# Edge-mask step constants, and ScalarE activation-table preloading on the fast path

A Trainium2 kernel in raw Bass, reviewed for correctness before it was run.

## The reference

~~~python
import numpy as np
import jax
import jax.numpy as jnp
def _softmax(x, axis=-1):
    return jax.nn.softmax(x, axis=axis)
def _gelu(x):
    return jax.nn.gelu(x, approximate=True)
def _silu(x):
    return jax.nn.silu(x)
def _sigmoid(x):
    return jax.nn.sigmoid(x)
def _layernorm(x, axis=-1, eps=1e-05):
    m = jnp.mean(x, axis=axis, keepdims=True)
    v = jnp.var(x, axis=axis, keepdims=True)
    return (x - m) / jnp.sqrt(v + eps)
def _scatter_add(tgt, idx, src, axis=0):
    return tgt.at[idx].add(src)
def _segment_sum(src, seg, n):
    return jax.ops.segment_sum(src, seg, n)
kernel_name = 'mk_adj_preln_d2_adj_r2_26a72e'
def setup_inputs(seed: int=0):
    np.random.seed(seed)
    _w = jnp.asarray
    def _rec_inputs():
        import jax
        import jax.numpy as jnp
        _gk = jax.random.key(seed)
        x = -0.000929 + 1 * jax.random.normal(jax.random.fold_in(_gk, 1), (8192, 128), jnp.float32)
        _a = jax.random.bernoulli(jax.random.fold_in(_gk, 2), 0.00195312, (8192, 8192))
        _a = jnp.logical_or(_a, jnp.swapaxes(_a, -1, -2))
        _a = jnp.logical_or(_a, jnp.eye(8192, dtype=bool))
        adj = _a.astype(jnp.int32)
        return (x, adj)
    x, adj = _rec_inputs()
    def _L0_gnn_setup():
        import jax, jax.numpy as jnp
        import numpy as np
        N = 4096
        IN = 128
        OUT = 128
        THR = 0.0001
        ALPHA = 0.2
        NEG = -1000000000.0
        key = jax.random.key(seed)
        k1, k2, k3, k4 = jax.random.split(key, 4)
        inp = jax.random.normal(k1, (N, IN), jnp.float32)
        W = jax.random.normal(k2, (IN, OUT), jnp.float32) * (1.414 * np.sqrt(2.0 / (IN + OUT)))
        a = jax.random.normal(k3, (2 * OUT, 1), jnp.float32) * (1.414 * np.sqrt(2.0 / (2 * OUT + 1)))
        adj = jax.random.randint(k4, (N, N), 0, 2, jnp.int32)
        return {'input': inp, 'W': W, 'a': a, 'adj': adj, 'M': N}
    _L0_gnn_all = _L0_gnn_setup()
    _L0_gnn_in = {k: v for k, v in _L0_gnn_all.items() if k in ('W', 'a')}
    del _L0_gnn_all
    def _L1_gnn_setup():
        import jax, jax.numpy as jnp
        import numpy as np
        ALPHA = 0.2
        NEG_INF = -9000000000000000.0
        key = jax.random.key(seed)
        k1, k2, k3, k4 = jax.random.split(key, 4)
        N, F_IN, F_OUT = (4096, 128, 128)
        h = jax.random.normal(k1, (N, F_IN), dtype=jnp.float32)
        adj = jax.random.randint(k2, (N, N), 0, 2, dtype=jnp.int32)
        W = jax.random.normal(k3, (F_IN, F_OUT), dtype=jnp.float32) * (1.414 / np.sqrt(F_IN))
        a = jax.random.normal(k4, (2 * F_OUT, 1), dtype=jnp.float32) * (1.414 / np.sqrt(2 * F_OUT))
        return {'h': h, 'adj': adj, 'W': W, 'a': a}
    _L1_gnn_all = _L1_gnn_setup()
    _L1_gnn_in = {k: v for k, v in _L1_gnn_all.items() if k in ('W', 'a')}
    del _L1_gnn_all
    return {'x': x, 'adj': adj, 'L0_gnn_W': _L0_gnn_in['W'], 'L0_gnn_a': _L0_gnn_in['a'], 'L1_gnn_W': _L1_gnn_in['W'], 'L1_gnn_a': _L1_gnn_in['a']}
def reference(x, adj, L0_gnn_W, L0_gnn_a, L1_gnn_W, L1_gnn_a):
    import jax
    import jax.numpy as jnp
    def _L0_gnn_ref(input, W, a, adj, M):
        import jax, jax.numpy as jnp
        import numpy as np
        N = 4096
        IN = 128
        OUT = 128
        THR = 0.0001
        ALPHA = 0.2
        NEG = -1000000000.0
        h = input @ W
        a_src = a[:OUT, 0]
        a_dst = a[OUT:, 0]
        e = jax.nn.leaky_relu((h[:M] @ a_src)[:, None] + (h @ a_dst)[None, :], negative_slope=ALPHA)
        valid = (adj[:M] > 0) & (h.sum(axis=1) != 0)[None, :]
        att = jax.nn.softmax(jnp.where(valid, e, NEG), axis=1)
        att = jnp.where(valid, att, 0.0)
        L = valid.sum(axis=1).astype(h.dtype)
        top = att.max(axis=1)
        attention = jnp.where(att >= THR, att, 0.0) * L[:, None]
        attention = jnp.where((top > THR)[:, None], attention, 0.0)
        h_prime = attention @ h
        return jax.nn.elu(h[:M] + h_prime)
    def _L1_gnn_ref(h, adj, W, a):
        import jax, jax.numpy as jnp
        import numpy as np
        ALPHA = 0.2
        NEG_INF = -9000000000000000.0
        Wh = h @ W
        F_out = W.shape[1]
        e_src = Wh @ a[:F_out, 0]
        e_dst = Wh @ a[F_out:, 0]
        e = jax.nn.leaky_relu(e_src[:, None] + e_dst[None, :], negative_slope=ALPHA)
        attention = jax.nn.softmax(jnp.where(adj > 0, e, NEG_INF), axis=1)
        h_prime = attention @ Wh
        return h_prime
    h = jnp.maximum(_layernorm(x, axis=-1), 0.0)
    x = x + _L0_gnn_ref(h, L0_gnn_W, L0_gnn_a, adj, 8192)
    h = jnp.maximum(_layernorm(x, axis=-1), 0.0)
    x = x + _L1_gnn_ref(h, adj, L1_gnn_W, L1_gnn_a)
    return x
_drawn_inputs = setup_inputs
def setup_inputs(seed=0):
    import zlib
    import numpy as np
    out = dict(_drawn_inputs(seed))
    spreads = {}
    factors = {'L1_gnn_a': 8.0}
    for name, (base, spread) in spreads.items():
        noise = np.random.default_rng([zlib.crc32(name.encode()), seed]).standard_normal(out[name].shape)
        drawn = base * np.exp(spread * noise) if base else spread * noise
        out[name] = jnp.asarray(drawn.astype(out[name].dtype))
    for name, factor in factors.items():
        out[name] = (out[name] * factor).astype(out[name].dtype)
    return out
~~~

## The kernel before

This version passed the check below.

Parts that the change does not touch are left out, as marked.

~~~python
from contextlib import ExitStack
import concourse.bass as bass
from concourse import mybir
ALU = mybir.AluOpType
ACT = mybir.ActivationFunctionType
AX = mybir.AxisListType
F32 = mybir.dt.float32
BF16 = mybir.dt.bfloat16
U8 = mybir.dt.uint8
U16 = mybir.dt.uint16
I32 = mybir.dt.int32
N = 8192
F = 128
P = 128
T = N // P
FZ = F + 1
HZ = F + 3
ALPHA = 0.2
THR = 1e-4
EPS = 1e-5
CH = 2048
NC = N // CH
SLOTS = 2
BP = P // 4
ADJS = 3
ACCS = 3
UJ = 8
U = T // UJ
UC = U // NC
Q = 16
QT = T // Q
QN = QT * P
XP = 8
XQ = 4
UN = 6
LEAD = 4
LOOPS = (T - LEAD) // UN
G = 8
GW = G * P
NG = T // G
BK = 4
HALVES = 2
COLS = 2
LC = N // BK // COLS
CT = T // COLS
SBT = 8
SUBS = CT // SBT
NSUB = T // SBT
PIECES = HALVES * BK * BK
ORDER = [3, 0, 1, 2, 4, 5, 6, 7]
KEPT = COLS * ORDER[0]
PASSES = list(range(NG * COLS)) + [KEPT + 1] + [COLS * g + c for g in ORDER[1:] for c in range(COLS)]
NA = 6
ER = 5
RING = 4
FOLDS = 8
CB = CH // P
STEEP = 200.0
FAST_SPREAD = 85.0
SHIFT = 30.0
MARGIN = 0.01
SMALL = 1e-30
NEVER = 1e30
def kernel_program(nc, x, adj, W0, a0, W1, a1, out):
    ctx = ExitStack()
    def sb(name, shape, dt=F32):
        return ctx.enter_context(nc.sbuf_tensor(name, shape, dt))
    def ps(name, cols):
        return ctx.enter_context(nc.psum_tensor(name, [P, cols], F32))
    sems = {}
    def sem(name):
        if name not in sems:
            sems[name] = ctx.enter_context(nc.semaphore(name))
        return sems[name]
    with ctx:
        arena = sb("arena", [P, 5 * N])
        def part(start, size):
            return arena[:, start:start + size]
        d_row = part(0, N)
# ... lines 80 to 84 left out
        h_all = sb("h_all", [P, T, HZ])
        half_step = sb("half_step", [P, 1])
        piece_rows = sb("piece_rows", [P, T * BK * COLS], I32)
        ident = sb("ident", [P, P])
        ones = sb("ones", [P, P])
        one_each = sb("one_each", [P, BP])
        a_three = sb("a_three", [P, 3])
        a_threes = [a_three, sb("a_three1", [P, 3])]
        W_exts = [sb(f"W_ext{i}", [P, F + 4]) for i in range(2)]
        WT = sb("WT", [P, P])[:]
# ... lines 95 to 97 left out
                                              ("mean", "var", "std", "rstd", "tmp", "invalid")]
        extremes = sb("extremes", [P, 3])[:]
        extreme = sb("extreme", [P, 1])
        extreme_diag = sb("extreme_diag", [P, 3])
        z_sums = sb("z_sums", [P, XP])
        z_sum_all = sb("z_sum_all", [P, 1])[:]
        verdict = sb("verdict", [P, 1])
        sd_next = sb("sd_next", [P, T, 3])
        rows_of = sb("rows_of", [P, BK, P])
        cnt = [sb(f"cnt{i}", [P, BK, G, COLS]) for i in range(2)]
        quarter_counts = sb("quarter_counts", [P, BK, G])
        inv = sb("inv", [P, G])
        fl = sb("fl", [P, G])
        mean_row = sb("mean_row", [P, F])
        sd_col = sb("sd_col", [P, T, 3])
        D_col = sb("D_col", [P, T])
        rho_col = sb("rho_col", [P, T])
        r_col = sb("r_col", [P, T])
        low_exp = sb("low_exp", [P, 2])
        at_risk = sb("at_risk", [P, T])
        path = sb("path", [P, 1], I32)
        lin = sb("lin", [P, T])
        top = sb("top", [P, 1])
        low = sb("low", [P, 1])
        base = sb("base", [P, 1])
        exp_bias = sb("exp_bias", [P, 3])
        flag = sb("flag", [P, 3])
        z_part = sb("z_part", [P, SLOTS, NC])
        cnt_part = sb("cnt_part", [P, SLOTS, NC])
        v_part = sb("v_part", [P, NC])
        v_top = sb("v_top", [P, 4])
        neg_m = sb("neg_m", [P, SLOTS])
        z_sum = sb("z_sum", [P, UN])
        n_edges = sb("n_edges", [P, UN])
        theta = sb("theta", [P, UN])
        scale = sb("scale", [P, UN])
        empty = sb("empty", [P, UN])
        x_res = rows_of[:, 0:ACCS, :]
        h_res = st[:].rearrange("p t k -> p (t k)").rearrange("p (b f) -> p b f", f=F)
        y = rows_of[:, ACCS, :]
        y_exp = WT
        rest = r_rows[:]
        x_out = piece_rows[:, 0:ACCS * F].bitcast(F32).rearrange("p (b f) -> p b f", f=F)
# ... lines 141 to 146 left out
        x_mid = nc.dram_tensor("x_mid", [N, F], F32, kind="Internal").ap()
        h_mid = nc.dram_tensor("h_mid", [N, F], F32, kind="Internal").ap()
        r_mid = nc.dram_tensor("r_mid", [1, N], F32, kind="Internal").ap()
        h1_mid = nc.dram_tensor("h1_mid", [NG - 1, P, GW], F32, kind="Internal").ap()
        d_mid = nc.dram_tensor("d_mid", [1, N], F32, kind="Internal").ap()
        edgesT = nc.dram_tensor("edgesT", [SUBS, P, SBT * GW], U8, kind="Internal").ap()
        packs = [part(h * CT * P, CT * P) for h in range(HALVES)]
        pack_bytes = [w.bitcast(U8).rearrange("p (a w k) -> p k a w", a=BK, k=BK) for w in packs]
        pack_words = [w.rearrange("p (a m j) -> p m a j", a=BK, j=BP) for w in packs]
        edges = part(2 * N, ER * SBT * GW // 4)
        edge_words = edges.rearrange("p (s b h i) -> p s h b i", s=ER, b=SBT, h=HALVES)
        edge_bytes = edges.bitcast(U8).rearrange("p (s b n k) -> p s b k n", s=ER, b=SBT, k=BK)
        edge_blocks = edges.bitcast(U8).rearrange("p (s w) -> p s w", s=ER)
        adj_in = [part(4 * N - (NA - i) * LC, LC).bitcast(I32) for i in range(NA)]
        assert 2 * N + ER * SBT * GW // 4 <= 4 * N - NA * LC
        adj_in_loaded = [sem(f"adj_in_loaded{i}") for i in range(NA)]
        masked = sem("masked")
        turned = sem("edges_turned")
# ... lines 165 to 233 left out
        TP = T // XP
# ... lines 235 to 256 left out
        def acc_tile(g, k):
            b = bank(g % 2 * (G // 2) + k // 2)
            return b[:, k % 2 * 256:k % 2 * 256 + FZ]
        def sums_of(g):
            four = bank(g % 2 * (G // 2), G // 2).rearrange("p (k c) -> p k c", c=256)
            return four[:, :, F]
# ... lines 263 to 266 left out
            r = r_ps if g == 0 else r_row[:, row * GW:(row + 1) * GW]
            return r.rearrange("p (k n) -> p k n", k=BK)
        def piece(n):
            g, c = divmod(PASSES[n // PIECES], COLS)
            r = n % PIECES
            h, k, a = r // (BK * BK), r // BK % BK, r % BK
            return g, c, h, k, a
        def load_piece(pool, n):
            g, c, h, k, a = piece(n)
            if n >= NA:
                pool.wait_ge(masked, n - NA + 1)
            column = ((g * G + 2 * k + h) * BK + a) * COLS + c
            pool.indirect_dma_start(adj_in[n % NA], None, adj_pieces,
                                    bass.IndirectOffsetOnAxis(ap=piece_rows[:, column:column + 1], axis=0))\
                .then_inc(adj_in_loaded[n % NA], 16)
        def mask_piece(act, n):
            g, c, h, k, a = piece(n)
            act.wait_ge(adj_in_loaded[n % NA], 16 * (n // NA + 1))
            if n >= PIECES and k == 0 and a == 0:
                act.wait_ge(turned, turn_number(n // PIECES - 1, h, SUBS - 1))
            into = cnt[g % 2][:, a, 2 * k + h, c:c + 1] if n < NG * COLS * PIECES else None
            nc.scalar.activation(pack_bytes[h][:, k, a], adj_in[n % NA], ACT.Sign, bias=half_step[:, 0:1], scale=STEEP,
                                 accum_out=into).then_inc(masked, 1)
        def turn_number(turn, h, s):
            return turn * HALVES * SUBS + h * SUBS + s + 1
        def place(turn, s):
            return (turn if turn < NG * COLS else turn + 1) * SUBS + s
        def slot(place):
            return place % ER
        def turn_edges(dve, turn, h, s):
            at = place(turn, s)
            if s == 0:
                dve.wait_ge(masked, turn * PIECES + (h + 1) * BK * BK)
            if at // SUBS in (KEPT + 1, KEPT + 2):
                dve.wait_ge(edges_stored, 16 * SUBS)
            nc.vector.transpose(edge_words[:, slot(at), h],
                                pack_words[h][:, s * SBT:(s + 1) * SBT])\
                .then_inc(turned, 1)
        def pool_fast(pool):
            steps = [0]
            def step(ins):
                steps[0] += 1
                ins.then_inc(index_made, 1)
# ... lines 310 to 391 left out
            sp.wait_ge(h1_stored, 16 * (NG - 1))
            sp.wait_ge(hr_ready, NG)
            sp.wait_ge(summed, NG * T)
            for i in range(NG - 1):
                sp.dma_start(h_all[:, part_of(1, i), 0:F], h1_mid[i].rearrange("p (t f) -> p t f", f=F))\
                    .then_inc(h1_loaded, 16)
            store_x(NG - 1)
            store_r(1)
            load_r(2, slice(0, N))
            sp.wait_ge(x_stored, 16 * NG)
            sp.wait_ge(z_turned[1], NG)
            for g in range(NG):
                load_residual(g)
                if g >= 1:
                    store_out(g - 1)
            store_out(NG - 1)
            sp.wait_ge(out_stored, 16 * BK * NG)
        def scalar_fast(act):
            def deviation(layer, no, c):
                act.wait_ge(var_ready[layer], no + 1)
                nc.scalar.activation(std[:, c], var[:, c], ACT.Sqrt).then_inc(std_ready[layer], 1)
            def keep_first_zT(i):
                act.wait_ge(z_turned[0], i + 1)
                if i >= 2:
                    act.wait_ge(h_done[0], 2 * (i - 1))
                nc.scalar.activation(zTs[i % 2], zT_ps(0, i), ACT.Relu).then_inc(zT_ready[0], 1)
            def keep_zT(i):
                act.wait_ge(z_turned[1], i + 1)
                nc.scalar.activation(yy, zT_ps(1, i), ACT.Relu, accum_out=z_sums[:, i:i + 1])\
                    .then_inc(zT_ready[1], 1)
            def keep_h(i):
                if i < NG - 1:
                    act.wait_ge(x_stored, 16 * (i + 1))
                for half in range(2):
                    act.wait_ge(h_done[1], 2 * i + half + 1)
                    ps = h_ps(1, i, half)
                    nc.scalar.activation(sd_next[:, half_of(i, half), :], ps[:, :, F:F + 3], ACT.Identity)\
                        .then_inc(sd_kept, 1)
                    into = tiles(ye)[:, half * TP // 2:(half + 1) * TP // 2, :] if i < NG - 1 \
                        else h_all[:, half_of(i, half), 0:F]
                    nc.scalar.activation(into, ps[:, :, 0:F], ACT.Identity).then_inc(h_kept[1], 1)
            def elu(g):
                act.wait_ge(acc_read, g + 1)
                if g >= 1:
                    act.wait_ge(h1_stored, 16 * g)
                nc.scalar.activation(ye, yy, ACT.Relu, scale=-1.0).then_inc(y_neg_ready, 1)
                act.wait_ge(y_neg_ready, g + 1)
                nc.scalar.activation(ye, ye, ACT.Exp, scale=-1.0).then_inc(y_exp_ready, 1)
            def make_hr(g):
                act.wait_ge(h_folded, g + 1)
                if g >= 1:
                    act.wait_ge(acc_read, g)
                for t in range(G):
                    b = g * G + t
                    last = nc.scalar.activation(tiles(hr)[:, t, :], h_all[:, b, 0:F], ACT.Identity,
                                                scale=D_inv[:, b:b + 1])
                last.then_inc(hr_ready, 1)
            def exps(layer):
                d = sds[layer][:, :, 1]
                act.wait_ge(lin_ready, layer + 1)
                nc.scalar.activation(r_col[:], lin[:], ACT.Exp, scale=ALPHA - 1.0).then_inc(r_ready, 1)
                nc.scalar.activation(D_col[:], d, ACT.Exp, scale=ALPHA, bias=exp_bias[:, 0:1])
                nc.scalar.activation(rho_col[:], d, ACT.Exp, scale=1.0 - ALPHA, bias=exp_bias[:, 1:2])\
                    .then_inc(exps_ready, 1)
                if layer == 0:
                    nc.scalar.activation(D_inv[:], d, ACT.Exp, scale=-ALPHA, bias=exp_bias[:, 2:3])
                    nc.scalar.activation(low_exp[:, 0:1], low[:], ACT.Exp, scale=ALPHA, bias=exp_bias[:, 0:1])
                    nc.scalar.activation(low_exp[:, 1:2], low[:], ACT.Exp, scale=1.0 - ALPHA, bias=exp_bias[:, 1:2])
            zT_at = {3: 0, 4: 1, 7: 2, 8: 3}
            for i in range(XP):
                load_x(act, i, 1)
            act.wait_ge(set_up, 1)
            deviation(0, 0, slice(0, T // 2))
            for i in range(PIECES):
                if i == 6:
                    deviation(0, 1, slice(T // 2, T))
                if i in zT_at:
                    keep_first_zT(zT_at[i])
                if i == PIECES - 2:
                    exps(0)
                mask_piece(act, i)
            for s in range(1, NG * COLS + 1):
                for i in range(PIECES):
                    if s % COLS == 0 and i == 8:
                        make_hr(s // COLS - 1)
                    if s % COLS == 0 and s >= 4 and i == 18:
                        deviation(1, s // COLS - 2, part_of(1, s // COLS - 2))
                    if s % COLS == 0 and s >= 4 and i == 29:
                        keep_zT(s // COLS - 2)
                    mask_piece(act, s * PIECES + i)
                    if s % COLS == 0 and s >= 4 and i == PIECES - 1:
                        keep_h(s // COLS - 2)
                    if s % COLS == 1 and s >= 3 and i == BK * BK:
                        elu((s - 3) // COLS)
            elu(NG - 1)
            deviation(1, NG - 1, part_of(1, NG - 1))
            keep_zT(NG - 1)
            keep_h(NG - 1)
            exps(1)
            for n in range((NG * COLS + 1) * PIECES, len(PASSES) * PIECES):
                mask_piece(act, n)
        def tensor_fast(pe):
            def join_counts(g):
                pe.wait_ge(quartered, g + 1)
                for a in range(BK):
                    last = nc.tensor.matmul(counts_at(g), rows_of[:, a, :], quarter_counts[:, a, :],
                                            start=False, stop=(a == BK - 1), skip_group_check=True)
                last.then_inc(counted, 1)
            def turn_W(layer):
                pe.wait_ge(w_loaded[layer], 48)
                if layer == 1:
                    pe.wait_ge(WT_ready, 1)
                nc.tensor.transpose(bank(6)[:, 0:P], W_exts[layer][:, 0:F], ident[:]).then_inc(W_turned, 1)
            def join_Wa(layer):
                pe.wait_ge(WT_ready, layer + 1)
                if layer == 1:
                    pe.wait_ge(W_ext_ready, 1)
                nc.tensor.matmul(bank(7)[:, 0:3], WT, a_threes[layer][:], start=True, stop=True).then_inc(Wa_done, 1)
# ... lines 510 to 528 left out
            def spread(layer):
                pe.wait_ge(extremes_ready, layer + 1)
                nc.tensor.transpose(spread_ps[0:3, 0:P], extremes, ident[:]).then_inc(extremes_turned, 1)
                pe.wait_ge(extreme_ready, layer + 1)
                nc.tensor.matmul(spread_ps[:, P:P + 3], ones[0:3, :], extreme_diag[0:3, :], start=True, stop=True)\
                    .then_inc(extreme_spread, 1)
                pe.wait_ge(diag_ready, layer + 1)
                for i in range(2):
                    c = slice(i * 512, (i + 1) * 512)
                    last = nc.tensor.matmul(r_ps[:, c], ones[:], r_diag[:, c], start=True, stop=True)
                last.then_inc(r_spread, 1)
                nc.tensor.transpose(rT_ps[0:T, 0:P], r_col[:], ident[:]).then_inc(r_turned, 1)
            def sum_tiles(layer, g):
                for j in range(T):
# ... lines 543 to 560 left out
                    elif g == 0 and j == 8:
# ... lines 562 to 564 left out
                        pe.wait_ge(risk_ready, 1)
                        nc.tensor.matmul(risk_ps[:, 0:1], ones[:], flag[:, 0:1], start=True, stop=True)\
                            .then_inc(risk_spread, 1)
            pe.wait_ge(ident_made, 2)
# ... lines 569 to 587 left out
        def vector_fast(dve):
# ... lines 589 to 629 left out
            def keep_zT(i):
                dve.wait_ge(z_turned[0], i + 1)
                if i >= 2:
                    dve.wait_ge(h_done[0], 2 * (i - 1))
                nc.vector.tensor_scalar(zTs[i % 2], zT_ps(0, i), 0.0, None, ALU.max).then_inc(zT_ready[0], 1)
            def keep_h(i):
                for half in range(2):
                    dve.wait_ge(h_done[0], 2 * i + half + 1)
                    nc.vector.tensor_copy(h_all[:, half_of(i, half), :], h_ps(0, i, half)).then_inc(h_kept[0], 1)
            def extreme_values(layer):
# ... lines 640 to 644 left out
                else:
                    dve.wait_ge(sd_kept, 2 * NG)
                nc.vector.tensor_reduce(extremes[:, 0:1], d, AX.X, ALU.max)
                if layer == 0:
                    nc.vector.tensor_scalar(invalid[:], sd[:, :, 2], 0.0, None, ALU.is_equal)
# ... lines 650 to 652 left out
                nc.vector.tensor_scalar(extremes[:, 1:2], extremes[:, 1:2], -1.0, None, ALU.mult)
                nc.vector.tensor_reduce(extremes[:, 2:3], invalid[:], AX.X, ALU.max).then_inc(extremes_ready, 1)
                dve.wait_ge(extremes_turned, layer + 1)
                link(nc.vector.tensor_reduce(extreme[0:3, :], spread_ps[0:3, 0:P], AX.X, ALU.max))
                nc.vector.tensor_scalar(extreme_diag[0:3, :], ident[0:3, 0:3], extreme[0:3, 0:1], None, ALU.mult)\
                    .then_inc(extreme_ready, 1)
# ... lines 659 to 664 left out
                if layer == 0:
                    nc.vector.tensor_scalar(exp_bias[:, 2:3], top[:], ALPHA, -SHIFT, ALU.mult, ALU.add)
                nc.vector.tensor_scalar(lin[:], sd[:, :, 0], top[:, 0:1], 0.0, ALU.add, ALU.max)\
                    .then_inc(lin_ready, 1)
            def diagonals(layer):
# ... lines 670 to 680 left out
            def judge(layer):
                link(nc.vector.tensor_tensor(flag[:, 2:3], top[:], low[:], ALU.subtract))
                link(nc.vector.tensor_scalar(flag[:, 2:3], flag[:, 2:3], FAST_SPREAD, None, ALU.is_gt))
                if layer == 0:
                    link(nc.vector.tensor_tensor(verdict[:], flag[:, 2:3], flag[:, 1:2], ALU.max))
                else:
                    link(nc.vector.tensor_tensor(flag[:, 2:3], flag[:, 2:3], flag[:, 1:2], ALU.max))
                    link(nc.vector.tensor_tensor(verdict[:], verdict[:], flag[:, 2:3], ALU.max))
                    dve.wait_ge(risk_spread, 1)
                    link(nc.vector.tensor_scalar(flag[:, 1:2], risk_ps[:, 0:1], 0.0, None, ALU.is_gt))
                    link(nc.vector.tensor_tensor(verdict[:], verdict[:], flag[:, 1:2], ALU.max))
                    nc.vector.tensor_copy(path[:], verdict[:])
            def fold(layer, i):
                D = D_col[:].rearrange("p (t o) -> p t o", o=1)
                if i == 0:
                    nc.vector.tensor_copy(h_all[:, :, F:FZ], D)
                c = slice(i * T // FOLDS, (i + 1) * T // FOLDS)
                nc.vector.tensor_tensor(h_all[:, c, 0:F], h_all[:, c, 0:F], D[:, c].to_broadcast([P, T // FOLDS, F]),
                                        ALU.mult).then_inc(h_folded, 1)
            def scales(g):
                mine = slice(g * G, (g + 1) * G)
                nc.vector.tensor_scalar(fl[:], r_col[:, mine], low_exp[:, 1:2], low_exp[:, 0:1], ALU.max, ALU.mult)
                dve.wait_ge(summed, (g + 1) * T)
                link(nc.vector.tensor_scalar(inv[:], sums_of(g), SMALL, 2.0, ALU.max, ALU.mult))
                nc.vector.scalar_tensor_tensor(at_risk[:, mine], sums_of(g), THR * 1.001, fl[:], ALU.mult, ALU.is_gt)
                link(nc.vector.reciprocal(inv[:], inv[:]))
                dve.wait_ge(counted, g + 1)
                link(nc.vector.scalar_tensor_tensor(inv[:], counts_at(g), float(N), inv[:], ALU.add, ALU.mult))
                dve.wait_ge(hr_ready, g + 1)
                if g >= 1:
                    dve.wait_ge(h_done[1], 2 * g)
            def scaled(g, k):
                cols = slice(k * F, (k + 1) * F)
                return nc.vector.scalar_tensor_tensor(yy[:, cols], acc_tile(g, k)[:, 0:F], inv[:, k:k + 1],
                                                      hr[:, cols], ALU.mult, ALU.add)
            def finish_0(g, step):
                if step == 0:
                    scales(g)
                elif step == 1:
                    for k in range(G // 2):
                        scaled(g, k)
                elif step == 2:
                    for k in range(G // 2, G):
                        last = scaled(g, k)
                    last.then_inc(acc_read, 1)
                elif step == 3:
                    dve.wait_ge(y_exp_ready, g + 1)
                    link(nc.vector.scalar_tensor_tensor(ye, ye, -1.0, yy, ALU.add, ALU.max))
                elif step == 4:
                    dve.wait_ge(xr_loaded, 16 * BK * (g + 1))
# ... lines 731 to 741 left out
            def finish_1(g):
                dve.wait_ge(summed, (NG + g + 1) * T)
                nc.vector.tensor_scalar(fl[:], sums_of(g), 0.0, None, ALU.is_le)
                link(nc.vector.tensor_scalar(inv[:], sums_of(g), SMALL, None, ALU.max))
                link(nc.vector.reciprocal(inv[:], inv[:]))
                dve.wait_ge(res_loaded, (g + 1) * 16)
                for k in range(G):
# ... lines 749 to 754 left out
                for k in range(G):
                    cols = slice(k * F, (k + 1) * F)
                    last = nc.vector.scalar_tensor_tensor(xo[:, cols], acc_tile(g, k)[:, 0:F], inv[:, k:k + 1],
                                                          xr[:, cols], ALU.mult, ALU.add)
                last.then_inc(acc_read, 1)
            def form_tiles(layer, g, between):
                for j in range(T):
# ... lines 762 to 768 left out
                    if m >= RING:
                        dve.wait_ge(summed, m - RING + 1)
                    nc.vector.scalar_tensor_tensor(wTs[m % RING].rearrange("p (k n) -> p k n", k=BK), r_of(layer, g),
                                                   rho_col[:, j:j + 1], edge_bytes[:, slot(m // SBT), j % SBT],
                                                   ALU.max, ALU.mult).then_inc(formed, 1)
                    between(j)
            def fold_next(layer, g, j):
                if g == 0 and j % (T // FOLDS) == 0 and j < T - T // FOLDS:
                    fold(layer, j // (T // FOLDS) + 1)
            def turn_next(layer, g, j):
                chunk = (layer * NG + g) * COLS + j // CT + 1
                turn = chunk if layer == 0 else chunk - 1
                if j % CT in turn_at and chunk != NG * COLS and turn < len(PASSES):
                    h, s = turn_at[j % CT]
                    at = place(turn, s)
                    if at >= ER:
                        dve.wait_ge(formed, (at - ER + 1) * SBT)
                    turn_edges(dve, turn, h, s)
            turn_at = {15: (0, 0), 17: (0, 1), 19: (0, 2), 24: (0, 3), 25: (1, 0), 27: (1, 1), 29: (1, 2), 31: (1, 3)}
            turn_late = {1: (1, 1), 3: (1, 2), 5: (1, 3)}
            finish_at = {5: 0, 7: 1, 9: 2, 34: 3, 36: 4, 37: 5, 44: 6, 45: 7, 46: 8}
            nc.vector.memset(half_step[:], -STEEP / 2)
            nc.vector.memset(a_threes[0][:, 2:3], 1.0)
            nc.vector.memset(a_threes[1][:, 2:3], 1.0)
            nc.vector.memset(ones[:], 1.0).then_inc(set_up, 1)
            link(nc.vector.memset(rows_of[:], 0.0))
            dve.wait_ge(ident_made, 2)
            link(nc.vector.tensor_reduce(one_each[:], ident[:].rearrange("p (b i) -> p i b", b=BK), AX.X, ALU.add))
            for a in range(BK):
                nc.vector.tensor_copy(rows_of[:, a, a * BP:(a + 1) * BP], one_each[:])
            keep_WT(0)
            for i in range(XP // 2):
                last = first_statistics(i)
            link(last)
            variance(0, slice(0, T // 2))
            first_statistics(4)
            inverse(0, 0, slice(0, T // 2))
            normalise(0, 0, x_part(0), x_part(0))
            normalise(0, 1, x_part(1), x_part(1))
            keep_WT(1)
            first_statistics(5)
            first_statistics(6)
            link(first_statistics(7))
# ... lines 812 to 866 left out
            for g in range(NG):
                if g == 1:
                    dve.wait_ge(r_loaded[2], 16)
                def between(j):
# ... lines 871 to 873 left out
                    if g == 0 and j == 2:
                        nc.vector.tensor_reduce(flag[:, 0:1], at_risk[:], AX.X, ALU.max).then_inc(risk_ready, 1)
                        link(nc.vector.tensor_reduce(z_sum_all, z_sums[:], AX.X, ALU.add))
                        nc.vector.tensor_scalar(mean_cols, ones[:], z_sum_all, 1.0 / N, ALU.mult, ALU.mult)\
                            .then_inc(mean_ready, 1)
                    if g == 0 and j == 12:
# ... lines 880 to 904 left out
        def general_prepare(layer, x_in, W_in, a_in):
# ... lines 906 to 917 left out
            WT = part(at, P)
# ... lines 919 to 963 left out
            TQ = T // XQ
# ... lines 965 to 981 left out
            def vector_rows(dve):
# ... lines 983 to 1027 left out
                d = sd_col[:, :, 1]
                nc.vector.tensor_reduce(extremes[:, 0:1], d, AX.X, ALU.max)
                if first:
                    nc.vector.tensor_scalar(invalid, sd_col[:, :, 2], 0.0, None, ALU.is_equal)
# ... lines 1032 to 1034 left out
                nc.vector.tensor_scalar(extremes[:, 1:2], extremes[:, 1:2], -1.0, None, ALU.mult)
                nc.vector.tensor_reduce(extremes[:, 2:3], invalid, AX.X, ALU.max).then_inc(extremes_ready, 1)
                nc.vector.scalar_tensor_tensor(d_valid, invalid, -NEVER, d, ALU.mult, ALU.add)\
                    .then_inc(d_valid_ready, 1)
                wait(dve, extremes_turned, 1, 1)
                link(nc.vector.tensor_reduce(extreme[0:3, :], ps_a[0:3, 0:P], AX.X, ALU.max))
                nc.vector.tensor_scalar(extreme_diag[0:3, :], ident[0:3, 0:3], extreme[0:3, 0:1], None, ALU.mult)\
                    .then_inc(extreme_ready, 1)
# ... lines 1043 to 1048 left out
                if not first:
                    wait(dve, hnT_ready, Q, Q)
                    link(nc.vector.tensor_reduce(hn_sum, hn_sums, AX.X, ALU.add))
                    nc.vector.tensor_scalar(mean_cols, ones[:], hn_sum, 1.0 / N, ALU.mult, ALU.mult)\
                        .then_inc(mean_ready, 1)
                    dve.wait_ge(mean_done, 1)
                    nc.vector.tensor_copy(mean_row[:], hn_ps[0][:, 0:F])
            def scalar_rows(act):
                def deviation(i):
                    c = slice(i * TQ, (i + 1) * TQ)
                    wait(act, var_ready, XQ, i + 1)
                    nc.scalar.activation(std[:, c], var[:, c], ACT.Sqrt).then_inc(std_ready, 1)
                def keep(q):
                    tiles = slice(q * QT, (q + 1) * QT)
# ... lines 1063 to 1077 left out
            def tensor_rows(pe):
# ... lines 1079 to 1105 left out
                wait(pe, extreme_ready, 1, 1)
                nc.tensor.matmul(ps_b[:, 0:3], ones[0:3, :], extreme_diag[0:3, :], start=True, stop=True)\
                    .then_inc(extreme_spread, 1)
                wait(pe, d_valid_ready, 1, 1)
# ... lines 1110 to 1117 left out
        def general_path(layer, x_in, x_to):
# ... lines 1119 to 1122 left out
            LK = 2 * NC
# ... lines 1124 to 1145 left out
            SHIFT_LINKS = 4
            TILE_LINKS = SHIFT_LINKS + (3 if first else 1)
            FINISH_LINKS = 3
            RES = 32 if first else 16
# ... lines 1150 to 1201 left out
            def scalar_rows(act):
# ... lines 1203 to 1208 left out
                def step(it, st):
                    for c in range(NC):
                        for u in range(c * UC, (c + 1) * UC):
                            move_unit(it, st, u)
                        if first and c == 1 and runs(st, 2):
                            wait(act, acc_read, it, 1, st - 1)
                            wait(act, rest_link, it, 2, (st - 3) * 2 + 1)
                            nc.scalar.activation(y_exp[:], y[:], ACT.Relu, scale=-1.0).then_inc(y_neg_ready, 1)
                            wait(act, y_neg_ready, it, 1, st - 1)
                            nc.scalar.activation(y_exp[:], y_exp[:], ACT.Exp, scale=-1.0).then_inc(y_exp_ready, 1)
                    if runs(st, 0):
                        wait(act, m_ready, it, 1, st + 1)
                        for c in range(NC):
                            w = weights[st % SLOTS][:, chunk(c)]
                            wait(act, lrelu_done, it, NC, st * NC + c + 1)
                            nc.scalar.activation(w, w, ACT.Exp, bias=neg_m[:, st % SLOTS:st % SLOTS + 1])\
                                .then_inc(e_ready, 1)
                steps(act, step)
# ... lines 1227 to 1259 left out
            def vector_rows(dve):
# ... lines 1261 to 1267 left out
                def probe(it, st, c):
# ... lines 1269 to 1273 left out
                    wait(dve, adj_used, it, LK, st * LK + c + 1)
                    nc.vector.tensor_reduce(v_part[:, c:c + 1], w, AX.X, ALU.max).then_inc(probe_link, 1)
                    wait(dve, probe_link, it, NC, st * NC + c + 1)
                    nc.vector.tensor_scalar(w, w, 0.0, None, ALU.is_gt, ALU.add,
                                            accum_out=cnt_part[:, st % SLOTS, c:c + 1]).then_inc(probed, 1)
                def shift(it, st):
                    wait(dve, probed, it, NC, (st + 1) * NC)
                    tlink(nc.vector.tensor_reduce(v_top[:, 0:1], v_part[:], AX.X, ALU.max), it, st, 1)
                    tlink(nc.vector.tensor_scalar(v_top[:, 1:2], v_top[:, 0:1], base[:, 0:1], None, ALU.add),
                          it, st, 2)
                    tlink(nc.vector.tensor_tensor(v_top[:, 2:3], v_top[:, 1:2],
                                                  sd_col[:, bass.ds(it * UN + st, 1), 0], ALU.add), it, st, 3)
                    tlink(nc.vector.scalar_tensor_tensor(v_top[:, 3:4], v_top[:, 2:3], ALPHA, v_top[:, 2:3],
                                                         ALU.mult, ALU.max), it, st, 4)
                    nc.vector.tensor_scalar(neg_m[:, st % SLOTS:st % SLOTS + 1], v_top[:, 3:4], -1.0, -MARGIN,
                                            ALU.mult, ALU.add).then_inc(m_ready, 1)
                def lrelu(it, st, c):
# ... lines 1291 to 1293 left out
                    wait(dve, lrelu_link, it, NC, st * NC + c + 1)
                    nc.vector.scalar_tensor_tensor(w, w, ALPHA, w, ALU.mult, ALU.max).then_inc(lrelu_done, 1)
                def mask(it, st, c):
                    w = weights[st % SLOTS][:, chunk(c)]
                    wait_adj(dve, it, st, NC + c)
                    wait(dve, e_ready, it, NC, st * NC + c + 1)
                    nc.vector.scalar_tensor_tensor(w, adj_buf[(st * LK + NC + c) % ADJS], 0.0, w, ALU.max, ALU.min,
                                                   accum_out=z_part[:, st % SLOTS, c:c + 1]).then_inc(adj_used, 1)
                def row_sums(it, st):
# ... lines 1303 to 1318 left out
                def finish(it, st):
# ... lines 1320 to 1323 left out
                    wait(dve, summed, it, U, (g + 1) * U)
                    flink(nc.vector.tensor_scalar(scale[:, b], z, SMALL, None, ALU.max), it, st, 1)
                    flink(nc.vector.reciprocal(scale[:, b], scale[:, b]), it, st, 2)
                    no = g // ACCS
                    dve.wait_ge(res_loaded[g % ACCS], it * (UN // ACCS * RES) + (no + 1) * RES)
                    if first:
                        flink(nc.vector.tensor_tensor(scale[:, b], scale[:, b], n_edges[:, b], ALU.mult), it, st, 3)
                        wait(dve, y_exp_ready, it, 1, g)
                        nc.vector.scalar_tensor_tensor(y[:], a[:, 0:F], scale[:, b], h_res[:, g % ACCS],
                                                       ALU.mult, ALU.add).then_inc(acc_read, 1)
                        return
                    if no >= 1:
                        dve.wait_ge(stored[g % ACCS], it * (UN // ACCS * 16) + no * 16)
                    flink(nc.vector.tensor_scalar(empty[:, b], z, 0.0, None, ALU.is_le), it, st, 3)
                    nc.vector.scalar_tensor_tensor(x_out[:, g % ACCS], a[:, 0:F], scale[:, b], x_res[:, g % ACCS],
                                                   ALU.mult, ALU.add).then_inc(acc_read, 1)
                    wait(dve, acc_read, it, 1, g + 1)
# ... lines 1341 to 1371 left out
                dve.wait_ge(d_loaded, 16)
                nc.vector.tensor_scalar(row2, d_row, base[:, 0:1], 0.0, ALU.subtract, ALU.max).then_inc(row_link, 1)
                dve.wait_ge(row_link, 1)
                steps(dve, step)
# ... lines 1376 to 1427 left out
_INS = ['x', 'adj', 'L0_gnn_W', 'L0_gnn_a', 'L1_gnn_W', 'L1_gnn_a']
_OUTS = [((8192, 128), 'float32')]
def kernel(**inputs):
# ... lines 1431 to 1436 left out
    for name in _INS:
        a = _np.ascontiguousarray(inputs[name])
        arrays[f"in_{name}_dram"] = a
        args.append(nc.dram_tensor(f"in_{name}_dram", a.shape, _mybir.dt.from_np(a.dtype), kind="ExternalInput").ap())
    for i, (shape, dtype) in enumerate(_OUTS):
        dt = _mybir.dt.from_np(_np.dtype(dtype))
        args.append(nc.dram_tensor(f"out_{i}_dram", shape, dt, kind="ExternalOutput").ap())
# ... lines 1444 to 1448 left out
~~~

## The change

The edge mask no longer needs a steep slope, because Sign gives the same ±1 for adj − 0.5. The scale argument is dropped, and the bias and the factor that undoes the ±1 count both come from one constant, HALF. Small one-column activations into a scratch tile `warm` are placed ahead of the Sqrt and Exp work. Their purpose is to bring each activation table in early, while ScalarE would otherwise wait on another engine, so the table switch leaves the critical path.

~~~diff
--- before.py
+++ after.py
@@ -54,9 +54,9 @@
 ER = 5
 RING = 4
 FOLDS = 8
 CB = CH // P
-STEEP = 200.0
+HALF = 0.5
 FAST_SPREAD = 85.0
 SHIFT = 30.0
 MARGIN = 0.01
 SMALL = 1e-30
@@ -115,8 +115,9 @@
         r_col = sb("r_col", [P, T])
         low_exp = sb("low_exp", [P, 2])
         at_risk = sb("at_risk", [P, T])
         path = sb("path", [P, 1], I32)
+        warm = sb("warm", [P, 1])
         lin = sb("lin", [P, T])
         top = sb("top", [P, 1])
         low = sb("low", [P, 1])
         base = sb("base", [P, 1])
@@ -284,9 +285,9 @@
             act.wait_ge(adj_in_loaded[n % NA], 16 * (n // NA + 1))
             if n >= PIECES and k == 0 and a == 0:
                 act.wait_ge(turned, turn_number(n // PIECES - 1, h, SUBS - 1))
             into = cnt[g % 2][:, a, 2 * k + h, c:c + 1] if n < NG * COLS * PIECES else None
-            nc.scalar.activation(pack_bytes[h][:, k, a], adj_in[n % NA], ACT.Sign, bias=half_step[:, 0:1], scale=STEEP,
+            nc.scalar.activation(pack_bytes[h][:, k, a], adj_in[n % NA], ACT.Sign, bias=half_step[:, 0:1],
                                  accum_out=into).then_inc(masked, 1)
         def turn_number(turn, h, s):
             return turn * HALVES * SUBS + h * SUBS + s + 1
         def place(turn, s):
@@ -409,8 +410,10 @@
         def scalar_fast(act):
             def deviation(layer, no, c):
                 act.wait_ge(var_ready[layer], no + 1)
                 nc.scalar.activation(std[:, c], var[:, c], ACT.Sqrt).then_inc(std_ready[layer], 1)
+            def call(function):
+                nc.scalar.activation(warm[:], ones[:, 0:1], function)
             def keep_first_zT(i):
                 act.wait_ge(z_turned[0], i + 1)
                 if i >= 2:
                     act.wait_ge(h_done[0], 2 * (i - 1))
@@ -460,12 +463,14 @@
             zT_at = {3: 0, 4: 1, 7: 2, 8: 3}
             for i in range(XP):
                 load_x(act, i, 1)
             act.wait_ge(set_up, 1)
+            call(ACT.Sqrt)
             deviation(0, 0, slice(0, T // 2))
             for i in range(PIECES):
                 if i == 6:
                     deviation(0, 1, slice(T // 2, T))
+                    call(ACT.Exp)
                 if i in zT_at:
                     keep_first_zT(zT_at[i])
                 if i == PIECES - 2:
                     exps(0)
@@ -483,9 +488,11 @@
                         keep_h(s // COLS - 2)
                     if s % COLS == 1 and s >= 3 and i == BK * BK:
                         elu((s - 3) // COLS)
             elu(NG - 1)
+            call(ACT.Sqrt)
             deviation(1, NG - 1, part_of(1, NG - 1))
+            call(ACT.Exp)
             keep_zT(NG - 1)
             keep_h(NG - 1)
             exps(1)
             for n in range((NG * COLS + 1) * PIECES, len(PASSES) * PIECES):
@@ -700,9 +707,9 @@
             def scales(g):
                 mine = slice(g * G, (g + 1) * G)
                 nc.vector.tensor_scalar(fl[:], r_col[:, mine], low_exp[:, 1:2], low_exp[:, 0:1], ALU.max, ALU.mult)
                 dve.wait_ge(summed, (g + 1) * T)
-                link(nc.vector.tensor_scalar(inv[:], sums_of(g), SMALL, 2.0, ALU.max, ALU.mult))
+                link(nc.vector.tensor_scalar(inv[:], sums_of(g), SMALL, 1.0 / HALF, ALU.max, ALU.mult))
                 nc.vector.scalar_tensor_tensor(at_risk[:, mine], sums_of(g), THR * 1.001, fl[:], ALU.mult, ALU.is_gt)
                 link(nc.vector.reciprocal(inv[:], inv[:]))
                 dve.wait_ge(counted, g + 1)
                 link(nc.vector.scalar_tensor_tensor(inv[:], counts_at(g), float(N), inv[:], ALU.add, ALU.mult))
@@ -786,9 +793,9 @@
                     turn_edges(dve, turn, h, s)
             turn_at = {15: (0, 0), 17: (0, 1), 19: (0, 2), 24: (0, 3), 25: (1, 0), 27: (1, 1), 29: (1, 2), 31: (1, 3)}
             turn_late = {1: (1, 1), 3: (1, 2), 5: (1, 3)}
             finish_at = {5: 0, 7: 1, 9: 2, 34: 3, 36: 4, 37: 5, 44: 6, 45: 7, 46: 8}
-            nc.vector.memset(half_step[:], -STEEP / 2)
+            nc.vector.memset(half_step[:], -HALF)
             nc.vector.memset(a_threes[0][:, 2:3], 1.0)
             nc.vector.memset(a_threes[1][:, 2:3], 1.0)
             nc.vector.memset(ones[:], 1.0).then_inc(set_up, 1)
             link(nc.vector.memset(rows_of[:], 0.0))
~~~

## The check

The check is the build for the chip, then a run in the instruction-level simulator with its race detector on. The run must end, and the outputs must be finite and agree with the reference within bounds. The ways it can end:

A. it passes
B. a data race: two accesses to the same memory (SBUF, PSUM or DRAM) that nothing orders, a PSUM bank conflict among them
C. a semaphore race: a wait that different increments can meet, or an increment or clear that is not ordered with a wait and can change what the wait sees
D. deadlock or hang: instructions wait on each other for ever, whether the build finds the cycle, the simulator stops, or the run times out
E. NaN or inf turns up in an output or on the way
F. wrong values: finite, but they differ from the reference by more than the check allows
G. a read of memory that was never written or still holds another tile's data, or an access out of bounds
H. the build refuses the kernel: no space, an operand or instruction that the hardware rules do not allow, or a check of the builder such as low-precision accumulation
I. the chip stops the program with an error

## The review, before the run

**Mask values.** `half_step` is now −0.5 and the scale falls back to its default of 1. Sign therefore sees −0.5 for adj = 0 and +0.5 for adj = 1, where it saw −100 and +100 before. The result is ±1 both times, so the bytes in `pack_bytes` and the sums in `cnt` are unchanged. The int32 input and uint8 output are as before.

**Count correction.** `1.0 / HALF` is 2.0, the old literal. `counts_at(g) + N` is still twice the degree, and `inv` still carries the half. `STEEP` has no remaining use in the lines shown.

**Source of the new calls.** `call` reads `ones[:, 0:1]`. VectorE writes it once, with `.then_inc(set_up, 1)`, and ScalarE passes `act.wait_ge(set_up, 1)` before the first call. No visible line writes `ones` again. Sqrt(1) and Exp(1) are finite.

**Semaphores and deadlock.** `call` neither increments nor waits, so every count is unchanged: `masked`, `std_ready`, `zT_ready` and `y_exp_ready`. No new cycle is possible.

**Space.** The visible SBUF tensors, with `st` taken as [P, T, 6] and `r_rows` as [P, P], come to about 212,200 bytes per partition. Rounding each to 32 bytes gives about 212,700. The Trainium skill's SBUF page leaves about 208 KiB (212,992) usable. `warm` adds 4 to 32 bytes and should fit, though narrowly, since some allocations are not visible.

**The scratch tile `warm`.** Four ScalarE instructions write the same [P, 1] bytes, and none carries a semaphore. The pairs are as follows.

- First Sqrt to first Exp. `deviation(0, 0)` follows the Sqrt and increments `std_ready[0]`. VectorE's `inverse(0, 0, ...)` should consume that before the second `var_ready[0]`, which `deviation(0, 1)` waits for. This pair is ordered if the hidden bodies are as their names say.
- First Exp to second Sqrt. Dozens of round trips lie between them through `masked`, `turned`, `h_done` and `acc_read`. This pair is ordered.
- Second Sqrt to second Exp. The sequence is `call(ACT.Sqrt)`, `deviation(1, NG - 1, ...)`, `call(ACT.Exp)`. The only wait between the two writes is `act.wait_ge(var_ready[1], no + 1)`. The last increment of `var_ready[1]` depends on `finish_0(NG - 1)`, which needs `y_exp_ready` from `elu(NG - 1)`. That `elu` is issued before the Sqrt call. No increment after the Sqrt call feeds the wait, and the Sqrt in `deviation` increments `std_ready` without ScalarE waiting on it. The two writes are separated by program order alone.

**Does program order on one engine count as order?** On silicon the ScalarE queue is strict FIFO and the value is never read, so nothing harmful would follow. The check, however, includes a race detector. The passing code gives evidence of how strict it is, since it puts semaphores on hazards inside one engine even where nothing is read back:

- `turn_edges` is preceded by `dve.wait_ge(formed, (at - ER + 1) * SBT)`. This makes VectorE wait on its own increments before it overwrites an edge slot that it read.
- `probe` waits on `probe_link` between a reduce that reads `w` and the in-place write of `w`. That is again a write after a read on one engine.
- `link(nc.vector.memset(rows_of[:], 0.0))` precedes partial rewrites of `rows_of`.

No visible line of the old kernel leaves two overlapping SBUF writes of one engine without a semaphore path. The last pair of `warm` writes is the first such case. A separate column per call, or an increment and wait, would close it.

**Least trusted place.** It is the Sqrt and Exp calls around `deviation(1, NG - 1, ...)`, both writing `warm[:]`. If the detector accepts FIFO order for write after write, nothing else found here fails.

A 41%, B 52%, C 1%, D 1%, E 0.5%, F 1%, G 0.5%, H 3%, I 0%.

Forecast: B

## The result

The version failed with a data race.

~~~text
RaceCondition: Single-core race (core 0)
WRITE(warm) without proper synchronization with prior op WRITE(warm) which is Activation instruction #697, but this WRITE is only synchronized with Activation instructions through #696.
Prior Instruction I-1595 : ACT Activation out=[dt.float32@warm_set:[[1, 128], [1, 1]]] in=[dt.float32@ones_set:[[128, 128], [1, 1]], 0, 1, 0] func=ActivationFunctionType.Sqrt 
Current Instruction I-1598 : ACT Activation out=[dt.float32@warm_set:[[1, 128], [1, 1]]] in=[dt.float32@ones_set:[[128, 128], [1, 1]], 0, 1, 0] func=ActivationFunctionType.Exp 
~~~

## The repair

A later version passed the same check. Against the failing version:

~~~diff
--- before.py
+++ after.py
@@ -110,19 +110,19 @@
         fl = sb("fl", [P, G])
         mean_row = sb("mean_row", [P, F])
         sd_col = sb("sd_col", [P, T, 3])
         D_col = sb("D_col", [P, T])
         rho_col = sb("rho_col", [P, T])
         r_col = sb("r_col", [P, T])
         low_exp = sb("low_exp", [P, 2])
         at_risk = sb("at_risk", [P, T])
         path = sb("path", [P, 1], I32)
-        warm = sb("warm", [P, 1])
+        warm = sb("warm", [P, 4])
         lin = sb("lin", [P, T])
         top = sb("top", [P, 1])
         low = sb("low", [P, 1])
         base = sb("base", [P, 1])
         exp_bias = sb("exp_bias", [P, 3])
         flag = sb("flag", [P, 3])
         z_part = sb("z_part", [P, SLOTS, NC])
         cnt_part = sb("cnt_part", [P, SLOTS, NC])
         v_part = sb("v_part", [P, NC])
@@ -405,20 +405,20 @@
                 load_residual(g)
                 if g >= 1:
                     store_out(g - 1)
             store_out(NG - 1)
             sp.wait_ge(out_stored, 16 * BK * NG)
         def scalar_fast(act):
             def deviation(layer, no, c):
                 act.wait_ge(var_ready[layer], no + 1)
                 nc.scalar.activation(std[:, c], var[:, c], ACT.Sqrt).then_inc(std_ready[layer], 1)
-            def call(function):
-                nc.scalar.activation(warm[:], ones[:, 0:1], function)
+            def warm_up(i, function):
+                nc.scalar.activation(warm[:, i:i + 1], ones[:, 0:1], function)
             def keep_first_zT(i):
                 act.wait_ge(z_turned[0], i + 1)
                 if i >= 2:
                     act.wait_ge(h_done[0], 2 * (i - 1))
                 nc.scalar.activation(zTs[i % 2], zT_ps(0, i), ACT.Relu).then_inc(zT_ready[0], 1)
             def keep_zT(i):
                 act.wait_ge(z_turned[1], i + 1)
                 nc.scalar.activation(yy, zT_ps(1, i), ACT.Relu, accum_out=z_sums[:, i:i + 1])\
                     .then_inc(zT_ready[1], 1)
@@ -458,24 +458,24 @@
                     .then_inc(exps_ready, 1)
                 if layer == 0:
                     nc.scalar.activation(D_inv[:], d, ACT.Exp, scale=-ALPHA, bias=exp_bias[:, 2:3])
                     nc.scalar.activation(low_exp[:, 0:1], low[:], ACT.Exp, scale=ALPHA, bias=exp_bias[:, 0:1])
                     nc.scalar.activation(low_exp[:, 1:2], low[:], ACT.Exp, scale=1.0 - ALPHA, bias=exp_bias[:, 1:2])
             zT_at = {3: 0, 4: 1, 7: 2, 8: 3}
             for i in range(XP):
                 load_x(act, i, 1)
             act.wait_ge(set_up, 1)
-            call(ACT.Sqrt)
+            warm_up(0, ACT.Sqrt)
             deviation(0, 0, slice(0, T // 2))
             for i in range(PIECES):
                 if i == 6:
                     deviation(0, 1, slice(T // 2, T))
-                    call(ACT.Exp)
+                    warm_up(1, ACT.Exp)
                 if i in zT_at:
                     keep_first_zT(zT_at[i])
                 if i == PIECES - 2:
                     exps(0)
                 mask_piece(act, i)
             for s in range(1, NG * COLS + 1):
                 for i in range(PIECES):
                     if s % COLS == 0 and i == 8:
                         make_hr(s // COLS - 1)
@@ -483,21 +483,21 @@
                         deviation(1, s // COLS - 2, part_of(1, s // COLS - 2))
                     if s % COLS == 0 and s >= 4 and i == 29:
                         keep_zT(s // COLS - 2)
                     mask_piece(act, s * PIECES + i)
                     if s % COLS == 0 and s >= 4 and i == PIECES - 1:
                         keep_h(s // COLS - 2)
                     if s % COLS == 1 and s >= 3 and i == BK * BK:
                         elu((s - 3) // COLS)
             elu(NG - 1)
-            call(ACT.Sqrt)
+            warm_up(2, ACT.Sqrt)
             deviation(1, NG - 1, part_of(1, NG - 1))
-            call(ACT.Exp)
+            warm_up(3, ACT.Exp)
             keep_zT(NG - 1)
             keep_h(NG - 1)
             exps(1)
             for n in range((NG * COLS + 1) * PIECES, len(PASSES) * PIECES):
                 mask_piece(act, n)
         def tensor_fast(pe):
             def join_counts(g):
                 pe.wait_ge(quartered, g + 1)
                 for a in range(BK):
~~~

## Which parts matter

Each of these was run through the same check:

- only the part of the repair at lines 119 to 119 (from `warm = sb("warm", [P, 1])`) of the failing version: was refused by the build ("AssertionError: activation free size mismatch: AP[0] has 4 elements per partition, AP[1] has 1 elements per partition /   line 900, in fast_program: @block.scalar /   line 902, in _: scalar_fast(act)")
- the repair without its part at lines 119 to 119 (from `warm = sb("warm", [P, 1])`) of the failing version: was refused by the build ("IndexError: slice (Some(1), Some(2), None) for dimension 1 is out of range [0, 1] for [128, 1] /   line 900, in fast_program: @block.scalar /   line 902, in _: scalar_fast(act)")

## Why

The fault is two unordered writes to the same bytes of `warm`, both by ScalarE. The lines are:

- `call(ACT.Sqrt)`, placed after `elu(NG - 1)`
- `call(ACT.Exp)`, placed after `deviation(1, NG - 1, part_of(1, NG - 1))`

Both run `nc.scalar.activation(warm[:], ones[:, 0:1], function)`. That line has no `.then_inc`, and `warm` was declared `[P, 1]`.

**Order of events.** In code order ScalarE issues:

- the two activations of `elu(NG - 1)`, the second with `.then_inc(y_exp_ready, 1)`
- the Sqrt write of `warm`
- the wait `act.wait_ge(var_ready[layer], no + 1)`
- the Sqrt into `std`
- the Exp write of `warm`

The wait is the only thing that could order the two `warm` writes. VectorE must first pass `dve.wait_ge(y_exp_ready, g + 1)` for the last `g`, and the statistics that lead to `var_ready[1]` presumably follow it, though those lines are left out. So the wait covers ScalarE's work through that `elu`. It covers nothing later, because the `warm` Sqrt signals nobody. The `std` Sqrt increments `std_ready[1]`, but ScalarE waits for nothing downstream of that before the Exp.

The message says the same. The prior write is "#697", and the Exp "is only synchronized with Activation instructions through #696", the instruction just before the `warm` Sqrt.

**Which Sqrt it is.** The visible code puts 680 activations ahead of the late Sqrt:

- setup trip: 14, plus 32 masks
- 16 later trips: 512 masks
- `make_hr`: 64
- `deviation`: 7
- `keep_zT`: 7
- `keep_h`: 28
- `elu`: 16

What remains up to #697 must come from something the visible count lacks. The early Sqrt has no activation before it in the visible code, so the late pair is the one reported.

**The repair.** `warm = sb("warm", [P, 4])` and `warm[:, i:i + 1]`, with indices 0 to 3, give each call its own column. No two writes overlap any more, so nothing needs ordering. This removes the conflict and does not merely hide it. It adds no semaphore and leaves the warm-up calls in their places.

The width, the column slice and the indices belong together. The wider tile alone was refused with "activation free size mismatch". The slices without the wider tile were refused with "IndexError: slice (Some(1), Some(2), None)…". These refusals show only that the parts depend on each other.

Renaming `call` to `warm_up` has no effect. `HALF`, the dropped `scale=STEEP` and `1.0 / HALF` are untouched in the passing version, so they play no part.

**Not settled.** Only the late Sqrt/Exp pair was reported. Two columns, with that pair in different ones, might have sufficed (not run). So might an increment on the late Sqrt and a ScalarE wait before the Exp (not run). Whether the warm-ups save time is not shown.

## On a chip

No harm is expected on a chip: no line shown reads `warm`, so it does not matter which of the two values stays there. The Trainium skill's PSUM page also calls ScalarE's queue strict FIFO, though no measurement shown tests two unsynchronised writes to one SBUF address, so this rests mainly on the code.

## The review in hindsight

The forecast was right, and so was the place. The deciding step was to take the `warm` writes pair by pair and ask what each intervening wait depends on. For the last pair the review wrote "No increment after the Sqrt call feeds the wait", and the tool's "through #696" against a prior write at #697 says exactly this.

The second step was to ask whether program order on one engine would satisfy the checker. The review answered from the passing code, which waits on its own engine's increments before `turn_edges` (in `turn_next`) and in `probe`.

It also separated the pairs that other traffic orders from the one that nothing orders, and only the latter was reported. The mask constants, which it closed as safe, stayed unchanged in the passing version. Its suggested cure, "A separate column per call", is the repair that passed; its alternative of an increment and a wait was not run.

No real flaw shows. The 41% left on a pass reflected doubt about how the checker treats FIFO order, which the run has now settled for two overlapping ScalarE writes in SBUF.

## What to carry to other kernels

When a change adds dummy or warm-up instructions that write a scratch tile, treat that tile like any other buffer: list its writes in pairs and find the semaphore path between each two. In this run the checker did not accept ScalarE's program order as order between two overlapping SBUF writes, although no line shown reads the value. Where a wait is meant to cover an earlier compute instruction of the same engine, check that this instruction, or a later compute instruction or drain on that engine, made an increment that the wait depends on. For an SBUF scratch tile that only ScalarE writes and nothing reads, giving each write its own bytes removes the conflict between those writes.
